# A change to a kernel

A Trainium2 kernel in Tile for eight cores. Each change is traced through the code before it is run; then its result is given, and at the end why.

## The inputs

From the reference program:

~~~python
kernel_name = 'mk_seq_postln_d1_jaxref_r4_8a79c0'
~~~

The reference program's inputs, by name, type and shape, before any split over the cores:

~~~text
L0_attn_hidden_states: bfloat16 [8, 1024, 256]
L0_attn_w_in: bfloat16 [1024, 256]
L0_attn_w_conv: bfloat16 [512, 1, 4]
L0_attn_w_xproj: bfloat16 [96, 512]
L0_attn_w_dt: bfloat16 [512, 64]
L0_attn_b_dt: bfloat16 [512]
L0_attn_A_log: bfloat16 [512, 16]
L0_attn_D: bfloat16 [512]
L0_attn_w_out: bfloat16 [256, 512]
L0_ffn_W_qkv: bfloat16 [256, 768]
L0_ffn_b_qkv: bfloat16 [768]
L0_ffn_W_gate: bfloat16 [256, 8]
L0_ffn_b_gate: bfloat16 [8]
L0_ffn_W_experts: bfloat16 [8, 256, 256]
L0_ffn_b_experts: bfloat16 [8, 256]
~~~

## The kernel

This version passes the check below. Parts that the changes do not touch are left out, as marked.

~~~python
from contextlib import ExitStack
from concourse import mybir
AL = mybir.AluOpType
AF = mybir.ActivationFunctionType
AX = mybir.AxisListType
BF = mybir.dt.bfloat16
F32 = mybir.dt.float32
ET = mybir.EngineType
L = 1024
T = 128
NT = L // T
NS = 16
SAFE = 70.0
EPS = 1e-5
def input_shard_spec():
    return {"L0_attn_hidden_states": (("core_a", "core_b", "hbm"), None, None)}
class Threads:
    def __init__(self):
        self.slot = 0
        self.live = []
    def add(self, gen, prio):
        self.live.append([prio, self.slot, gen])
        self.live.sort(key=lambda t: t[0])
    def run(self, budget):
        for t in list(self.live):
            while budget > 0 and t[1] <= self.slot:
                try:
                    wait, cost = next(t[2])
                except StopIteration:
                    self.live.remove(t)
                    break
                t[1] = self.slot + wait
                budget -= cost
        self.slot += 1
def kernel(tc, ins, outs):
    with tc.manual_schedule(engines={ET.PE, ET.Activation, ET.DVE, ET.Pool}):
        body(tc, ins, outs)
def body(tc, ins, outs):
    nc = tc.nc
    out = outs[0]
    V, S, G, PE = nc.vector, nc.scalar, nc.gpsimd, nc.tensor
# ... lines 42 to 48 left out
    combd = nc.dram_tensor("combd", [NT, 8 * T], BF)
    cdram = nc.dram_tensor("cdram", [NT, NS * T], BF)
    with ExitStack() as st:
# ... lines 52 to 54 left out
        WM = stm.enter_context(tc.sbuf_pool(name="mamba", bufs=2, side="right"))
# ... lines 56 to 60 left out
        def big(name="big"):
            return psA.tile([128, 1024], F32, tag="big", name=name)
        def dbxt(name="dbx"):
            return psB.tile([128, 512], F32, tag="dbx", name=name)
        def yt(name="y"):
            return psC.tile([128, 512], F32, tag="y", name=name)
        def pvt(name="pv"):
            return psC.tile([128, 512], F32, tag="pv", name=name)
        wcb = P0.tile([128, 4, 4], BF, name="wcb")
        nc.sync.dma_start(out=wcb[:], in_=w_conv[:, :, :].rearrange("(b p) o k -> p b (o k)", p=128))
        wi = P0.tile([128, 8, 256], BF, name="wi")
        wiv = w_in[:, :].rearrange("(b p) h -> p b h", p=128)
        nc.scalar.dma_start(out=wi[:, 0:4], in_=wiv[:, 0:4])
        xs = P1.tile([128, 8, 256], BF, name="xs")
        xv = x_in[0].rearrange("(b p) h -> p b h", p=128)
        nc.sync.dma_start(out=xs[:, 0:2], in_=xv[:, 0:2])
        alog = P0.tile([128, 4, 16], BF, name="alog")
        nc.scalar.dma_start(out=alog[:], in_=A_log[:, :].rearrange("(b p) n -> p b n", p=128))
        wx = P0.tile([96, 512], BF, name="wx")
# ... lines 80 to 82 left out
        wdt = P0.tile([128, 4, 64], BF, name="wdt")
        nc.sync.dma_start(out=wdt[:], in_=w_dt[:, :].rearrange("(b p) r -> p b r", p=128))
        bdtb = P0.tile([128, 4], BF, name="bdtb")
        db = P0.tile([128, 4], BF, name="db")
# ... lines 87 to 91 left out
        wo = P0.tile([128, 2, 512], BF, name="wo")
        nc.sync.dma_start(out=wo[:], in_=w_out[:, :].rearrange("(b p) d -> p b d", p=128))
        wq = P0.tile([128, 2, 512], BF, name="wq")
        nc.sync.dma_start(out=wq[:], in_=W_qkv[:, 0:512].rearrange("(b p) d -> p b d", p=128))
        wvg = P1.tile([128, 2, 264], BF, name="wvg")
        bvg = P1.tile([1, 264], BF, name="bvg")
        bqk = P0.tile([128, 8], BF, name="bqk")
        ident = P1.tile([128, 128], BF, name="ident")
        V.memset(ident[:], 1.0)
        G.affine_select(out=ident[:], in_=ident[:], pattern=[[-1, 128]], compare_op=AL.is_equal,
                        fill=0.0, base=0, channel_multiplier=1)
        wqk = P1.tile([128, 2, 2, NS, 32], BF, name="wqk")
        V.memset(wqk[:].rearrange("p a b c d -> p (a b c d)").bitcast(F32), 0.0)
        for _ in range(7):
# ... lines 106 to 108 left out
        xT = P0.tile([128, 2, L + 4], BF, name="xT")
        V.memset(xT[:, :, 0:3], 0.0)
        V.memset(bqk[:], 0.0)
        neghalf = P1.tile([128, 2], F32, name="neghalf")
        V.memset(neghalf[:], -0.5)
        ones1 = P1.tile([1, 128], BF, name="ones1")
# ... lines 115 to 124 left out
        Apos = P1.tile([128, 4, 16], F32, name="Apos")
        S.activation(out=Apos[:], in_=alog[:], func=AF.Exp)
        Ad = WM.tile([128, 4, NS, 128], BF, name="Ad", bufs=1)
        def make_Ad(b):
            G.affine_select(out=Ad[:, b], in_=Apos[:, b, :].unsqueeze(2).to_broadcast([128, NS, 128]),
                            pattern=[[0, NS], [-1, 128]], compare_op=AL.is_equal, fill=0.0, base=0, channel_multiplier=1)
        make_Ad(0)
        dconv = P0.tile([128, 4, 4, 128], BF, name="dconv")
# ... lines 133 to 135 left out
        vaug = P1.tile([128, 8, NS, 32], BF, name="vaug")
        def load_xT(b0, nb):
            ps = big("xTp")
            for hb in range(2):
                for i in range(nb):
                    PE.matmul(out=ps[:, hb * 512 + i * 128: hb * 512 + (i + 1) * 128],
                              lhsT=xs[:, b0 + i, hb * 128:(hb + 1) * 128], rhs=ident[:], start=True, stop=True)
            S.copy(out=xT[:, :, 3 + b0 * 128: 3 + (b0 + nb) * 128],
                   in_=ps[:].rearrange("p (h t) -> p h t", h=2)[:, :, 0:nb * 128])
        load_xT(0, 2)
        wf = P0.tile([128, 4, 2, 4, 128], BF, name="wf")
# ... lines 147 to 156 left out
        wxT = P1.tile([128, 4, 96], BF, name="wxT")
# ... lines 158 to 161 left out
        V.tensor_copy(out=wxT[:].rearrange("p b c -> p (b c)"), in_=ps[:, 0:384])
        wdT = P1.tile([64, 512], BF, name="wdT")
# ... lines 164 to 166 left out
        S.copy(out=wdT[:], in_=ps[0:64, 0:512])
        bdt = P1.tile([128, 4], F32, name="bdt")
        dd = P1.tile([128, 4], F32, name="dd")
        ddiag = P1.tile([128, 4, 128], BF, name="ddiag")
        wr = P0.tile([128, 2, 512], BF, name="wr")
        hs = P1.tile([128, 4, L], BF, name="hs")
        gt = P1.tile([128, 4, L], BF, name="gt")
        delta = P1.tile([128, 4, L], BF, name="delta")
        dtT = P1.tile([80, L], BF, name="dtT")
        Btok = P1.tile([128, NT, NS], F32, name="Btok")
        def silu_a(ps, n):
            th = P0.tile([128, 512], F32, tag="th", name="th", bufs=2)
            S.activation(out=th[:, 0:n], in_=ps, func=AF.Tanh)
            return th
        def silu_b(o, th, ps, n):
            V.scalar_tensor_tensor(out=o, in0=th[:, 0:n], scalar=1.0, in1=ps, op0=AL.add, op1=AL.mult)
        def hs_mm(ps, b, t0, n, lo, hi):
            kh = [(k, hb) for k in range(4) for hb in range(2)]
            for i in range(lo, hi):
                k, hb = kh[i]
                PE.matmul(out=ps[:, 0:n], lhsT=wf[:, b, hb, k, :], rhs=xT[:, hb, t0 + k: t0 + k + n],
                          start=(i == 0), stop=(i == 7))
        def g_mm(ps, b, t0, n):
            for hb in range(2):
                PE.matmul(out=ps[:, 0:n], lhsT=wr[:, hb, b * 128:(b + 1) * 128],
                          rhs=xT[:, hb, t0 + 3: t0 + 3 + n], start=(hb == 0), stop=(hb == 1))
# ... lines 193 to 207 left out
        def pre_d(t0, n, b0):
            ps = big("dtp")
            for i in range(2):
                PE.matmul(out=ps[:, i * 512: i * 512 + n], lhsT=wdT[:, (b0 + i) * 128:(b0 + i + 1) * 128],
                          rhs=dtT[0:64, t0:t0 + n], start=True, stop=True)
            for i in range(2):
                S.activation(out=delta[:, b0 + i, t0:t0 + n], in_=ps[:, i * 512: i * 512 + n], func=AF.Softplus,
                             bias=bdt[:, b0 + i:b0 + i + 1])
# ... lines 216 to 242 left out
                        def pend(b=b, t1=t1, m=m, tg=tg, pg=pg):
                            silu_b(gt[:, b, t1:t1 + m], tg, pg[:, 0:m], m)
# ... lines 245 to 253 left out
        zl = P1.tile([128, 4, NS], F32, name="zl")
        x1 = P1.tile([128, 8, 256], BF, name="x1")
        x1T = P1.tile([128, 2, L], BF, name="x1T")
        qk = P1.tile([128, 8, L], BF, name="qk")
        lg = P1.tile([128, 8, 8], F32, name="lg")
        comb = P1.tile([128, 8, 8], F32, name="comb")
        combb = P1.tile([128, 8, 8], BF, name="combb")
        woT = P1.tile([128, 4, 256], BF, name="woT")
        bqf = P1.tile([128, 8], F32, name="bqf")
        nm = P1.tile([128, 32], F32, name="nm")
        blkf = P1.tile([128, 4], F32, name="blkf")
        blk = P1.tile([128, 4], BF, name="blk")
        flag = P1.tile([1, 1], mybir.dt.int32, name="flag")
        def defer(n, fn):
            def gen():
                yield n, 0
                fn()
            g_ = gen()
            next(g_)
            th_.live.append([-1, th_.slot + n, g_])
            th_.live.sort(key=lambda t: t[0])
# ... lines 275 to 277 left out
        def mprep_gen(j):
            t0 = j * T
            while j not in pre_done:
                yield 1, 0
            cb = WM.tile([128, NS, T], BF, tag="cb", name="cb")
            nc.sync.dma_start(out=cb[:].rearrange("p n t -> p (n t)"),
                              in_=cdram[j].unsqueeze(0).to_broadcast([128, NS * T]))
            Bd = WM.tile([128, NS, 128], BF, tag="Bd", name="Bd")
            G.affine_select(out=Bd[:], in_=Btok[:, j, :].unsqueeze(2).to_broadcast([128, NS, 128]),
                            pattern=[[0, NS], [-1, 128]], compare_op=AL.is_equal, fill=0.0, base=0, channel_multiplier=1)
            u = WM.tile([128, 4, T], BF, tag="u", name="u", bufs=1)
            V.tensor_tensor(out=u[:], in0=delta[:, :, t0:t0 + T], in1=hs[:, :, t0:t0 + T], op=AL.mult)
            uT = WM.tile([128, 512], BF, tag="uT", name="uT")
            chunk[j] = (cb, Bd, uT)
            yield 1, 0
            ps = big("uTp")
            for b in range(4):
                PE.matmul(out=ps[:, b * 128:(b + 1) * 128], lhsT=u[:, b, :], rhs=ident[:], start=True, stop=True)
            S.copy(out=uT[:], in_=ps[:, 0:512])
            chunk_ready.add(j)
            yield 1, 250
        steps = [(j, b) for j in range(NT) for b in range(4)]
        NSTEP = len(steps)
        atile, wtile, ztile, zctile, ytile = {}, {}, {}, {}, {}
        def dA(i, h):
            j, b = steps[i]
            if h == 0:
                atile[i] = WM.tile([128, NS, T], F32, tag="a", name="a", bufs=3)
            ps = big("ad")
            for n in range(8):
                PE.matmul(out=ps[:, n * T:(n + 1) * T], lhsT=Ad[:, b, 8 * h + n, :], rhs=delta[:, b, j * T:(j + 1) * T],
                          start=True, stop=True)
            S.activation(out=atile[i][:, 8 * h:8 * h + 8, :].rearrange("p n t -> p (n t)"), in_=ps[:], func=AF.Exp,
                         scale=-1.0)
        def wmem(i):
            j, b = steps[i]
            a = atile[i]
            if j > 0:
                w = WM.tile([128, NS], BF, tag="w", name="w", bufs=3)
                V.tensor_tensor(out=w[:], in0=a[:, :, 0], in1=zl[:, b, :], op=AL.mult)
                wtile[i] = w
            V.memset(a[:, :, 0:1], 0.0)
        dxt = {}
        def dbx(i, q):
            if i >= NSTEP:
                return
            j, b = steps[i]
            cb, Bd, uT = chunk[j]
            dx = dbxt()
            n0 = 4 * q
            PE.matmul(out=dx[:], lhsT=uT[:, b * 128:(b + 1) * 128],
                      rhs=Bd[:, n0:n0 + 4, :].rearrange("p n t -> p (n t)"), start=True, stop=(j == 0))
            if j > 0:
                PE.matmul(out=dx[:].rearrange("p (n t) -> p n t", n=4)[:, :, 0], lhsT=ident[:],
                          rhs=wtile[i][:, n0:n0 + 4], start=False, stop=True)
            dxt[(i, q)] = dx
        def scan(i, q):
            if q == 0:
                ztile[i] = WM.tile([128, NS, T], BF, tag="z", name="z", bufs=2)
            z, a = ztile[i], atile[i]
            V.tensor_tensor_scan(out=z[:, 4 * q:4 * q + 4, :].rearrange("p n t -> p (n t)"),
                                 data0=a[:, 4 * q:4 * q + 4, :].rearrange("p n t -> p (n t)"),
                                 data1=dxt.pop((i, q))[:], initial=0.0, op0=AL.mult, op1=AL.add)
        def zmul(i, h):
            j, b = steps[i]
            zc = WM.tile([128, 8, T], BF, tag="zc", name="zc", bufs=4)
            G.tensor_tensor(out=zc[:], in0=ztile[i][:, 8 * h:8 * h + 8, :], in1=chunk[j][0][:, 8 * h:8 * h + 8, :], op=AL.mult)
            zctile[(i, h)] = zc
        def ysum(i, h):
            j, b = steps[i]
            if b == 0 and h == 0:
                ytile[j] = yt()
            yp = ytile[j][:, b * T:(b + 1) * T]
            if h == 0:
                PE.matmul(out=yp, lhsT=ddiag[:, b, :], rhs=hs[:, b, j * T:(j + 1) * T], start=True, stop=False)
            zc = zctile.pop((i, h))
            for n in range(8):
                PE.matmul(out=yp, lhsT=ident[:], rhs=zc[:, n, :], start=False, stop=(h == 1 and n == 7))
        def ln_stats(r, tag):
            stt = W2.tile([128, 6], F32, tag="bst" + tag, name="bst")
            mv = W2.tile([128, 2], F32, tag="bmv" + tag, name="bmv")
            rs = W2.tile([128, 1], F32, tag="brs" + tag, name="brs")
            V.bn_stats(out=stt[:], in_=r)
            V.bn_aggr(out=mv[:], in_=stt[:])
            G.tensor_scalar(out=rs[:], in0=mv[:, 1:2], scalar1=EPS, scalar2=1.0, op0=AL.add, op1=AL.mult)
            G.tensor_tensor(out=rs[:], in0=rs[:], in1=neghalf[:, 0:1], op=AL.pow)
            return mv, rs
        posted = set()
        def post_gen(j):
            t0 = j * T
            yg = W2.tile([128, 4, T], BF, tag="yg", name="yg")
            V.tensor_tensor(out=yg[:], in0=ytile[j][:].rearrange("p (b t) -> p b t", b=4), in1=gt[:, :, t0:t0 + T], op=AL.mult)
            yield 1, 0
            po = big("po")
            for b in range(4):
                PE.matmul(out=po[:, 0:256], lhsT=yg[:, b, :], rhs=woT[:, b, :], start=(b == 0), stop=(b == 3))
            yield 1, 430
            r = W2.tile([128, 256], F32, tag="r", name="r")
            V.tensor_tensor(out=r[:], in0=po[:, 0:256], in1=xs[:, j, :], op=AL.add)
            mv, rs = ln_stats(r[:], "a")
            yield 5, 0
            V.tensor_scalar(out=x1[:, j, :], in0=r[:], scalar1=mv[:, 0:1], scalar2=rs[:], op0=AL.subtract, op1=AL.mult)
            yield 1, 0
            ps = big("x1Tp")
            for hb in range(2):
                PE.matmul(out=ps[:, hb * 128: (hb + 1) * 128], lhsT=x1[:, j, hb * 128:(hb + 1) * 128], rhs=ident[:],
                          start=True, stop=True)
            S.copy(out=x1T[:, :, t0:t0 + T], in_=ps[:, 0:256].rearrange("p (h t) -> p h t", h=2))
            yield 2, 150
            for qk_ in range(2):
                ps = big("qkp")
                for g in range(4):
                    for kb in range(2):
                        PE.matmul(out=ps[:, g * T:(g + 1) * T],
                                  lhsT=wqk[:, kb, qk_, 4 * g:4 * g + 4, :].rearrange("p h i -> p (h i)"),
                                  rhs=x1T[:, kb, t0:t0 + T], start=(kb == 0), stop=(kb == 1))
                def addb(ps=ps, qk_=qk_):
                    V.tensor_tensor(out=qk[:, 4 * qk_:4 * qk_ + 4, t0:t0 + T],
                                    in0=ps[:, 0:512].rearrange("p (g t) -> p g t", g=4),
                                    in1=bqf[:, 4 * qk_:4 * qk_ + 4].unsqueeze(2).to_broadcast([128, 4, T]), op=AL.add)
                defer(1, addb)
                yield 1, 430
            ps = big("vp")
            for kb in range(2):
                PE.matmul(out=ps[:, 0:264], lhsT=x1T[:, kb, t0:t0 + T], rhs=wvg[:, kb, :], start=(kb == 0), stop=False)
            PE.matmul(out=ps[:, 0:264], lhsT=ones1[:], rhs=bvg[:], start=False, stop=True)
            S.copy(out=vaug[:, j, :, 0:16], in_=ps[:, 0:256].rearrange("p (h d) -> p h d", h=NS))
            defer(1, lambda: V.tensor_copy(out=lg[:, j, :], in_=ps[:, 256:264]))
            posted.add(j)
            yield 2, 350
            sq = W2.tile([128, 8, T], BF, tag="sq", name="sq", bufs=1)
            G.tensor_tensor(out=sq[:], in0=qk[:, :, t0:t0 + T], in1=qk[:, :, t0:t0 + T], op=AL.mult)
            yield 5, 0
            ps = big("sqn")
            for g in range(8):
                PE.matmul(out=ps[:, 4 * g:4 * g + 4], lhsT=sq[:, g, :], rhs=blk[:], start=True, stop=True)
            yield 1, 100
            if j == 0:
                V.tensor_copy(out=nm[:], in_=ps[:, 0:32])
            else:
                V.tensor_tensor(out=nm[:], in0=nm[:], in1=ps[:, 0:32], op=AL.max)
            if j == NT - 1:
                yield 1, 0
                yield from guard_gen()
        def gate(a, b):
            n = b - a
            sh = [128, n, 8]
            m8 = W2.tile([128, 8, 8], F32, tag="m8", name="m8")[:, 0:n]
            e8 = W2.tile([128, 8, 8], F32, tag="e8", name="e8")[:, 0:n]
            mk = W2.tile([128, 8, 8], F32, tag="mk", name="mk")[:, 0:n]
            s8 = W2.tile([128, 8], F32, tag="s8", name="s8")[:, 0:n]
            for i in range(n):
                V.max(out=m8[:, i, :], in_=lg[:, a + i, :])
            V.tensor_tensor(out=e8, in0=lg[:, a:b, :], in1=m8[:, :, 0:1].to_broadcast(sh), op=AL.subtract)
            S.activation(out=e8, in_=e8, func=AF.Exp)
            yield 2, 0
            V.tensor_reduce(out=s8, in_=e8, op=AL.add, axis=AX.X)
            V.reciprocal(out=s8, in_=s8)
            V.tensor_tensor(out=mk, in0=lg[:, a:b, :], in1=m8[:, :, 1:2].to_broadcast(sh), op=AL.is_ge)
            V.tensor_tensor(out=e8, in0=e8, in1=mk, op=AL.mult)
            V.tensor_tensor(out=comb[:, a:b, :], in0=e8, in1=s8.unsqueeze(2).to_broadcast(sh), op=AL.mult)
            V.tensor_copy(out=combb[:, a:b, :], in_=comb[:, a:b, :])
            yield 1, 0
        acco = None
        late = {}
        pending = []
        adone = {}
        def flush():
            while pending:
                pending.pop(0)()
        def job(g, q0, qn, segs, addn):
            groups, cur, used = [], [], 0
            total = sum(n for _, _, n in segs)
            ng = -(-total // 512)
            size = -(-total // (ng * 128)) * 128
            for kb, qa, n in segs:
                while n:
                    m = min(n, size - used)
                    cur.append((kb, qa, m, used))
                    used += m
                    qa += m
                    n -= m
                    if used == size:
                        groups.append((cur, used))
                        cur, used = [], 0
            if cur:
                groups.append((cur, used))
            lastk, firstk = {}, {}
            for grp, _ in groups:
# ... lines 467 to 471 left out
            for gi, (grp, used) in enumerate(groups):
                if any(kb == 7 for kb, _, _, _ in grp) and 7 not in posted:
                    flush()
                    yield from wait_post(7)
                pts = []
                for pr in range(2):
# ... lines 478 to 488 left out
                    pt = W2.tile([128, 2, 512], BF, tag="pt", name="pt", bufs=6)
# ... lines 490 to 492 left out
                def pvmm(gi=gi, grp=grp, pts=pts):
# ... lines 494 to 509 left out
                    def evac():
                        if addn:
                            V.tensor_tensor(out=late["acco"][:, g, q0:q0 + addn], in0=pv[:, 0:addn],
                                            in1=late["acco"][:, g, q0:q0 + addn], op=AL.add)
                        if qn > addn:
                            V.tensor_copy(out=late["acco"][:, g, q0 + addn:q0 + qn], in_=pv[:, addn:qn])
                    if gi == len(groups) - 1:
                        defer(1, evac)
                pending.append(pvmm)
        def stage_jobs(j):
            t = 128 * j
            for part in range(2):
                for g in range(4):
                    if part == 0 and j >= 4:
                        yield ("A", g, 0, 512, [(j, 0, 512)], 512)
                    elif part == 0 and j == 7:
                        pass
                    elif part == 1:
                        q0 = 512 if j >= 4 else 0
                        segs = ([(j, q0, t - q0)] if t > q0 else []) + [(kb, t, 128) for kb in range(j + 1)]
                        yield ("B", g, q0, t + 128 - q0, segs, t - q0)
        def open_late():
            st0.close()
            P9 = st.enter_context(tc.sbuf_pool(name="late", bufs=1))
            late["acco"] = P9.tile([128, 4, L], F32, name="acco")
            late["wex"] = P9.tile([128, 2, 8, 256], BF, name="wex")
            for kb in range(2):
                nc.sync.dma_start(out=late["wex"][:, kb], in_=W_e[:, kb * 128:(kb + 1) * 128, :].rearrange("e p f -> p e f"))
            late["be"] = P9.tile([8, 256], BF, name="be")
            nc.sync.dma_start(out=late["be"][:], in_=b_e[:, :])
            late["accm"] = P9.tile([128, 8, 256], F32, name="accm")
            late["mine"] = P9.tile([128, 8, 256], BF, name="mine")
        def wait_post(j):
            while j not in posted:
                yield 1, 0
        def master():
            yield from pre_gen(256, 384, [(0, 256), (256, 384)])
            yield from pre_gen(640, 384, [(640, 384)])
            open_late()
            yield from wait_post(1)
            for g in range(4):
                yield from job(g, 0, 256, [(0, 0, 256), (1, 0, 256)], 0)
            for j in range(2, 7):
                if j not in posted:
                    flush()
                yield from wait_post(j)
                for _, g, q0, qn, segs, addn in stage_jobs(j):
                    yield from job(g, q0, qn, segs, addn)
            flush()
            while not guarded:
                yield 1, 0
            yield 2, 0
            fallback()
            for g in range(4):
                yield from job(g, 0, 512, [(7, 0, 512)], 512)
            flush()
            defer(2, lambda: adone.update({0: True}))
            for g in range(4):
                yield from job(g, 512, 384, [(7, 512, 384)], 384)
            flush()
            defer(2, lambda: adone.update({1: True}))
            for g in range(4):
                yield from job(g, 896, 128, [(kb, 896, 128) for kb in range(8)], 0)
            flush()
            defer(2, lambda: adone.update({2: True}))
        guarded = []
        def guard_gen():
            nmb = W2.tile([128, 32], BF, tag="nmb", name="nmb", bufs=1)
            V.tensor_scalar(out=nmb[:], in0=nm[:], scalar1=1.02, scalar2=None, op0=AL.mult)
            yield 1, 0
            ps = big("nmT")
            PE.matmul(out=ps[0:32, 0:128], lhsT=nmb[:], rhs=ident[:], start=True, stop=True)
            yield 1, 0
            m32 = W2.tile([32, 1], BF, tag="m32", name="m32", bufs=1)
            V.tensor_reduce(out=m32[:], in_=ps[0:32, 0:128], op=AL.max, axis=AX.X)
            yield 1, 0
            ps = big("nmR")
            PE.matmul(out=ps[0:1, 0:32], lhsT=m32[:], rhs=ident[0:32, 0:32], start=True, stop=True)
            yield 1, 0
            row = W2.tile([1, 32], F32, tag="row", name="row", bufs=1)
            V.tensor_copy(out=row[:], in_=ps[0:1, 0:32])
            V.tensor_tensor(out=row[:, 0:16], in0=row[:, 0:16], in1=row[:, 16:32], op=AL.mult)
            V.tensor_reduce(out=row[:, 16:17], in_=row[:, 0:16], op=AL.max, axis=AX.X)
            V.tensor_scalar(out=row[:, 17:18], in0=row[:, 16:17], scalar1=16.0 * SAFE * SAFE, scalar2=None, op0=AL.is_le)
            V.tensor_copy(out=flag[:], in_=row[:, 17:18])
            guarded.append(1)
            yield 1, 0
        def fallback():
            safe = nc.values_load(flag[0:1, 0:1], min_val=0, max_val=1)
            with tc.If(safe < 1):
                mz = late["PT"].tile([128, 8, 4, 128], BF, name="mz")
                V.memset(mz[:].rearrange("p a b c -> p (a b c)").bitcast(F32), 0.0)
                for qb in range(8):
                    for g in range(4):
                        for s in range(4):
                            sc = big("msc")
                            for h in range(2):
                                PE.matmul(out=sc[:, h * 512:(h + 1) * 512],
                                          lhsT=qk[32 * s:32 * s + 32, g, qb * 128:(qb + 1) * 128],
                                          rhs=qk[32 * s:32 * s + 32, 4 + g, h * 512:(h + 1) * 512], start=True, stop=True,
                                          tile_position=(32 * s, 0), skip_group_check=True)
                            V.tensor_reduce(out=mz[:, qb, g, 32 * s + 16:32 * s + 17], in_=sc[:], op=AL.max, axis=AX.X)
                for qb in range(8):
                    for g in range(4):
                        ps = big("mT")
                        PE.matmul(out=ps[:, 0:128], lhsT=mz[:, qb, g, :], rhs=ident[:], start=True, stop=True)
                        V.tensor_tensor(out=qk[:, g, qb * 128:(qb + 1) * 128], in0=qk[:, g, qb * 128:(qb + 1) * 128],
                                        in1=ps[:, 0:128], op=AL.subtract)
                for g in range(4):
                    for q0, qn in ((0, 512), (512, 384)):
                        pv = pvt("pv")
                        for kb in range(7):
                            for pr in range(2):
                                sc = big("sc")
                                for h in range(2):
                                    s = 2 * pr + h
                                    PE.matmul(out=sc[:, h * 512:h * 512 + qn],
                                              lhsT=qk[32 * s:32 * s + 32, 4 + g, kb * 128:(kb + 1) * 128],
                                              rhs=qk[32 * s:32 * s + 32, g, q0:q0 + qn], start=True, stop=True,
                                              tile_position=(32 * s, 0), skip_group_check=True)
                                pt = W2.tile([128, 2, 512], BF, tag="pt", name="pt", bufs=6)
                                S.activation(out=pt[:, :, 0:qn], in_=sc[:].rearrange("p (h c) -> p h c", h=2)[:, :, 0:qn],
                                             func=AF.Exp, scale=0.25)
                                for h in range(2):
                                    s = 2 * pr + h
                                    PE.matmul(out=pv[32 * s:32 * s + 32, 0:qn], lhsT=vaug[:, kb, 4 * g + s, :],
                                              rhs=pt[:, h, 0:qn], start=(kb == 0), stop=(kb == 6),
                                              tile_position=(0, 32 * s), skip_group_check=True)
                        V.tensor_copy(out=late["acco"][:, g, q0:q0 + qn], in_=pv[:, 0:qn])
        def weights_gen():
            ps = big("wrp")
            for hb in range(2):
                for b in range(4):
                    PE.matmul(out=ps[:, hb * 512 + b * 128: hb * 512 + (b + 1) * 128],
                              lhsT=wi[:, 4 + b, hb * 128:(hb + 1) * 128], rhs=ident[:], start=True, stop=True)
            S.activation(out=wr[:].rearrange("p h d -> p (h d)"), in_=ps[:], func=AF.Copy, scale=0.5)
            yield 4, 430
            ps = big("wop")
            for b in range(4):
                for i in range(2):
                    PE.matmul(out=ps[:, b * 256 + i * 128: b * 256 + (i + 1) * 128], lhsT=wo[:, i, b * 128:(b + 1) * 128],
                              rhs=ident[:], start=True, stop=True)
            S.copy(out=woT[:].rearrange("p b c -> p (b c)"), in_=ps[:])
            yield 2, 430
            for kb in range(2):
                V.tensor_copy(out=wqk[:, kb, :, :, 0:16], in_=wq[:, kb, :].rearrange("p (a h i) -> p a h i", a=2, h=NS))
            yield 1, 0
            ind = P0.tile([128, 1], F32, name="ind")
            V.tensor_reduce(out=ind[:], in_=ident[:].rearrange("p (s i) -> p i s", s=4)[:, 16, :], op=AL.add, axis=AX.X)
            V.tensor_reduce(out=blkf[:], in_=ident[:].rearrange("p (s i) -> p s i", s=4), op=AL.add, axis=AX.X)
            V.tensor_copy(out=blk[:], in_=blkf[:])
            V.tensor_copy(out=bqf[:], in_=bqk[:])
            V.tensor_scalar(out=bqf[:, 4:8], in0=bqf[:, 4:8], scalar1=ind[:], scalar2=None, op0=AL.add)
            yield 1, 0
# ... lines 664 to 670 left out
            def pend(b=b, th=th, ps=ps):
                silu_b(hs[:, b, 0:256], th, ps[:, 0:256], 256)
        pend()
        V.tensor_copy(out=bdt[:], in_=bdtb[:])
# ... lines 675 to 678 left out
        for _ in mprep_gen(0):
            pass
        dA(0, 0)
        dA(0, 1)
        dA(1, 0)
        dA(1, 1)
        wmem(0)
        dbx(0, 0)
        dbx(0, 1)
        V.tensor_copy(out=dd[:], in_=db[:])
        for b in range(4):
            V.tensor_scalar(out=ddiag[:, b, :], in0=ident[:], scalar1=dd[:, b:b + 1], scalar2=None, op0=AL.mult)
        V.memset(vaug[:].rearrange("p a b c -> p (a b c)").bitcast(F32), 0.0)
        V.memset(vaug[:, :, :, 16:17], 1.0)
        make_Ad(2)
        make_Ad(3)
# ... lines 695 to 698 left out
        for i in range(NSTEP):
            for q in range(4):
                if q in (0, 2) and i + 2 < NSTEP:
                    dA(i + 2, q // 2)
                if q == 1 and i + 1 < NSTEP:
                    wmem(i + 1)
                scan(i, q)
                if q == 1:
                    zmul(i, 0)
                    if i >= 1:
                        ysum(i - 1, 0)
                if q == 3:
                    if steps[i][0] < NT - 1:
                        V.tensor_copy(out=zl[:, steps[i][1], :], in_=ztile[i][:, :, T - 1])
                    zmul(i, 1)
                    if i >= 1:
                        ysum(i - 1, 1)
                        if steps[i][1] == 0:
                            th_.add(post_gen(steps[i][0] - 1), 2)
                if q == 1 and steps[i][1] == 1 and 1 <= steps[i][0] < NT - 1:
                    th_.add(mprep_gen(steps[i][0] + 1), 0)
                th_.run(900 if i < 7 else BUDGET)
                if q == 2 and steps[i][1] == 3 and i + 1 < NSTEP:
                    while steps[i + 1][0] not in chunk_ready:
                        th_.run(BUDGET)
                dbx(*((i, q + 2) if q < 2 else (i + 1, q - 2)))
        stm_tiles = None
        ysum(NSTEP - 1, 0)
        ysum(NSTEP - 1, 1)
        def moe_prep(tb):
            cT = PT.tile([8, 128], BF, tag="cT", name="cT", bufs=2)
            pc = dbxt("combT")
            PE.matmul(out=pc[0:8, 0:128], lhsT=combb[:, tb, :], rhs=ident[:], start=True, stop=True)
            yield 1, 0
            V.tensor_copy(out=cT[:], in_=pc[0:8, 0:128])
            nc.sync.dma_start(out=combd[tb].rearrange("(e t) -> e t", e=8), in_=cT[:])
            cB = PT.tile([128, 8, T], BF, tag="cB", name="cB", bufs=2)
            nc.sync.dma_start(out=cB[:].rearrange("p e t -> p (e t)"), in_=combd[tb].unsqueeze(0).to_broadcast([128, 8 * T]))
            xe = PT.tile([128, 2, 8, T], BF, tag="xe", name="xe", bufs=2)
            for hb in range(2):
                G.tensor_tensor(out=xe[:, hb], in0=cB[:],
                                in1=x1T[:, hb, tb * T:(tb + 1) * T].unsqueeze(1).to_broadcast([128, 8, T]), op=AL.mult)
            mprep[tb] = (cT, xe)
            yield 1, 0
        mprep = {}
        def moe_gen(tb):
            cT, xe = mprep.pop(tb)
            ps = dbxt("moep")
            PE.matmul(out=ps[:, 0:256], lhsT=cT[:], rhs=late["be"][:], start=True, stop=False)
            for i in range(16):
                hb, e = divmod(i, 8)
                PE.matmul(out=ps[:, 0:256], lhsT=xe[:, hb, e, :], rhs=late["wex"][:, hb, e, :], start=False, stop=(i == 15))
                if i % 4 == 3:
                    late["moe"] = True
                    yield 1, 0
            V.tensor_tensor(out=late["accm"][:, tb, :], in0=ps[:, 0:256], in1=x1[:, tb, :], op=AL.add)
        def fin_gen(a, b):
            n = b - a
            ab = PT.tile([128, n, 4, T], BF, name=f"ab{a}")
            r = PT.tile([128, n, 256], F32, name=f"r{a}")
            st6 = PT.tile([128, n, 6], F32, name=f"st{a}")
            mv = PT.tile([128, n, 2], F32, name=f"mv{a}")
            rs = PT.tile([128, n], F32, name=f"rs{a}")
            rc = PT.tile([128, n, NS], F32, name=f"rc{a}")
            for i in range(n):
                V.tensor_copy(out=ab[:, i], in_=late["acco"][:, :, (a + i) * T:(a + i + 1) * T])
            yield 2, 0
            for i in range(n):
                ps = dbxt("ftp")
                for g in range(4):
                    PE.matmul(out=ps[:, g * 128:(g + 1) * 128], lhsT=ab[:, i, g, :], rhs=ident[:], start=True, stop=True)
                yield 1, 0
                pv4 = ps[:].rearrange("p (h c) -> p h c", c=32)
                V.reciprocal(out=rc[:, i], in_=pv4[:, :, 16])
                V.tensor_tensor(out=r[:, i].rearrange("p (h d) -> p h d", d=16), in0=pv4[:, :, 0:16],
                                in1=rc[:, i].unsqueeze(2).to_broadcast([128, NS, 16]), op=AL.mult)
            while moed[0] < b:
                yield 1, 0
            V.tensor_tensor(out=r[:], in0=r[:], in1=late["accm"][:, a:b, :], op=AL.add)
            for i in range(n):
                V.bn_stats(out=st6[:, i], in_=r[:, i])
            for i in range(n):
                V.bn_aggr(out=mv[:, i], in_=st6[:, i])
            G.tensor_scalar(out=rs[:], in0=mv[:, :, 1], scalar1=EPS, scalar2=1.0, op0=AL.add, op1=AL.mult)
            G.tensor_tensor(out=rs[:], in0=rs[:], in1=neghalf[:, 0:1].to_broadcast([128, n]), op=AL.pow)
            yield 2, 0
            for i in range(n):
                V.tensor_scalar(out=late["mine"][:, a + i, :], in0=r[:, i], scalar1=mv[:, i, 0:1], scalar2=rs[:, i:i + 1],
                                op0=AL.subtract, op1=AL.mult)
        moed = [0]
        pieces = [(0, 4), (4, 7), (7, 8)]
        stm.close()
        PT = st.enter_context(tc.sbuf_pool(name="recv", bufs=1, side="right"))
        late["PT"] = PT
        every = [PT.tile([128, 8, (b - a) * 256], BF, name=f"every{q}") for q, (a, b) in enumerate(pieces)]
        with tc.collective(replica_groups=[list(range(8))], shared_outs=[e[:] for e in every], sems=len(pieces)) as cc:
            def send(q):
                a, b = pieces[q]
                cc.remote_dma_broadcast_einops(every[q][:], late["mine"][:, a:b].rearrange("p i c -> p (i c)"),
                                               remote_sem=cc.sems[q], repeat="R p f -> S p R f")
            late["tail"] = True
            def fin_thread():
                for q, (a, b) in enumerate(pieces):
                    while q not in adone:
                        yield 1, 0
                    yield from fin_gen(a, b)
                    send(q)
                    yield 1, 0
            def moe_thread():
                yield from gate(0, 7)
                for tb in range(2):
                    yield from moe_prep(tb)
                yield 4, 0
                for tb in range(NT):
                    yield from moe_gen(tb)
                    moed[0] = tb + 1
                    if tb + 2 == 7:
                        while 7 not in posted:
                            yield 1, 0
                        yield 2, 0
                        yield from gate(7, 8)
                    if tb + 2 < NT:
                        yield from moe_prep(tb + 2)
                    yield 1, 0
            th_.add(post_gen(7), 1)
            th_.add(moe_thread(), 10)
            th_.add(fin_thread(), 11)
            while th_.live:
                late["moe"] = False
                th_.run(1000)
                if not late["moe"] and 2 not in adone:
                    wps = dbxt("warm")
                    for _ in range(1):
                        PE.matmul(out=wps[:], lhsT=ident[:], rhs=wqk[:, 0].rearrange("p a b c -> p (a b c)")[:, 0:512],
                                  start=True, stop=True)
            for q in range(len(pieces)):
                cc.wait_inc(cc.sems[q], 16, acquire=[every[q][:]])
        ov = out[:, :, :].rearrange("r (b p) h -> p r b h", p=128)
        for q, (a, b) in enumerate(pieces):
            for tb in range(a, b):
                nc.sync.dma_start(
                    out=ov[:, :, tb, :], in_=every[q][:, :, (tb - a) * 256:(tb - a + 1) * 256])
BUDGET = 500
~~~

## The check

Each version is built for the chip and then run in the instruction-level simulator with its race detector on. The run must end, and the outputs must be finite and agree with the reference within bounds. A version can fail by a data race, a semaphore race, a deadlock, NaN or inf, wrong values, a read of memory that it has not written, or a refusal by the build. The simulator fills memory that was never written with NaN and refuses most reads of bytes that still belong to an earlier tile. Tile gives a tile its slot at its first write; tiles of one tag take their slots in the order in which the code first writes them, while other ready work may be reordered; a deadlock over slots is found when the kernel is built. The race detector takes semaphore waits and drains, with what follows from them, as order. Queue order serves between TensorE's matmuls and transposes, except in the row-tile case below; on another engine it does not order a compute instruction's write after an earlier compute instruction's read, whatever the distance. It also counts as data races, when nothing orders them, two engines on one PSUM bank and 32-partition quadrant, reads included; two matmuls from different row tiles of one tiling mode into one bank and quadrant; and two Pool instructions in which different Q7 cores both read or both write the same 16 partitions, the cores being counted from each operand's start partition. A wait on an engine's compute instruction covers its earlier compute instructions. Most reads of SBUF or PSUM bytes last written under another tensor's name are refused, padding included.

## Change 1, to the kernel above

~~~diff
--- before.py
+++ after.py
@@ -316,7 +316,8 @@
                 w = WM.tile([128, NS], BF, tag="w", name="w", bufs=3)
                 V.tensor_tensor(out=w[:], in0=a[:, :, 0], in1=zl[:, b, :], op=AL.mult)
                 wtile[i] = w
-            V.memset(a[:, :, 0:1], 0.0)
+        def wzero(i):
+            V.memset(atile[i][:, :, 0:1], 0.0)
         dxt = {}
         def dbx(i, q):
             if i >= NSTEP:
@@ -365,6 +366,7 @@
         posted = set()
         def post_gen(j):
             t0 = j * T
+            yield 1, 0
             yg = W2.tile([128, 4, T], BF, tag="yg", name="yg")
             V.tensor_tensor(out=yg[:], in0=ytile[j][:].rearrange("p (b t) -> p b t", b=4), in1=gt[:, :, t0:t0 + T], op=AL.mult)
             yield 1, 0
@@ -375,7 +377,7 @@
             r = W2.tile([128, 256], F32, tag="r", name="r")
             V.tensor_tensor(out=r[:], in0=po[:, 0:256], in1=xs[:, j, :], op=AL.add)
             mv, rs = ln_stats(r[:], "a")
-            yield 5, 0
+            yield (5 if j < NT - 1 else 2), 0
             V.tensor_scalar(out=x1[:, j, :], in0=r[:], scalar1=mv[:, 0:1], scalar2=rs[:], op0=AL.subtract, op1=AL.mult)
             yield 1, 0
             ps = big("x1Tp")
@@ -406,8 +408,8 @@
             posted.add(j)
             yield 2, 350
             sq = W2.tile([128, 8, T], BF, tag="sq", name="sq", bufs=1)
-            G.tensor_tensor(out=sq[:], in0=qk[:, :, t0:t0 + T], in1=qk[:, :, t0:t0 + T], op=AL.mult)
-            yield 5, 0
+            S.activation(out=sq[:], in_=qk[:, :, t0:t0 + T], func=AF.Square)
+            yield 2, 0
             ps = big("sqn")
             for g in range(8):
                 PE.matmul(out=ps[:, 4 * g:4 * g + 4], lhsT=sq[:, g, :], rhs=blk[:], start=True, stop=True)
@@ -417,7 +419,6 @@
             else:
                 V.tensor_tensor(out=nm[:], in0=nm[:], in1=ps[:, 0:32], op=AL.max)
             if j == NT - 1:
-                yield 1, 0
                 yield from guard_gen()
         def gate(a, b):
             n = b - a
@@ -549,23 +550,29 @@
             yield from wait_post(1)
             for g in range(4):
                 yield from job(g, 0, 256, [(0, 0, 256), (1, 0, 256)], 0)
-            for j in range(2, 7):
+            for j in range(2, 6):
                 if j not in posted:
                     flush()
                 yield from wait_post(j)
                 for _, g, q0, qn, segs, addn in stage_jobs(j):
                     yield from job(g, q0, qn, segs, addn)
-            flush()
-            while not guarded:
-                yield 1, 0
-            yield 2, 0
-            fallback()
+            if 6 not in posted:
+                flush()
+            yield from wait_post(6)
+            for g in range(4):
+                yield from job(g, 0, 512, [(6, 0, 512)], 512)
+            def jobB(g):
+                yield from job(g, 512, 384, [(kb, 768, 128) for kb in range(8)] + [(6, 512, 256), (7, 512, 256)], 256)
+            yield from jobB(0)
+            if 7 not in posted:
+                flush()
+            yield from wait_post(7)
             for g in range(4):
                 yield from job(g, 0, 512, [(7, 0, 512)], 512)
             flush()
             defer(2, lambda: adone.update({0: True}))
-            for g in range(4):
-                yield from job(g, 512, 384, [(7, 512, 384)], 384)
+            for g in range(1, 4):
+                yield from jobB(g)
             flush()
             defer(2, lambda: adone.update({1: True}))
             for g in range(4):
@@ -616,26 +623,28 @@
                         V.tensor_tensor(out=qk[:, g, qb * 128:(qb + 1) * 128], in0=qk[:, g, qb * 128:(qb + 1) * 128],
                                         in1=ps[:, 0:128], op=AL.subtract)
                 for g in range(4):
-                    for q0, qn in ((0, 512), (512, 384)):
+                    for q0 in (0, 512):
                         pv = pvt("pv")
-                        for kb in range(7):
+                        for kb in range(8):
                             for pr in range(2):
                                 sc = big("sc")
                                 for h in range(2):
                                     s = 2 * pr + h
-                                    PE.matmul(out=sc[:, h * 512:h * 512 + qn],
+                                    PE.matmul(out=sc[:, h * 512:(h + 1) * 512],
                                               lhsT=qk[32 * s:32 * s + 32, 4 + g, kb * 128:(kb + 1) * 128],
-                                              rhs=qk[32 * s:32 * s + 32, g, q0:q0 + qn], start=True, stop=True,
+                                              rhs=qk[32 * s:32 * s + 32, g, q0:q0 + 512], start=True, stop=True,
                                               tile_position=(32 * s, 0), skip_group_check=True)
                                 pt = W2.tile([128, 2, 512], BF, tag="pt", name="pt", bufs=6)
-                                S.activation(out=pt[:, :, 0:qn], in_=sc[:].rearrange("p (h c) -> p h c", h=2)[:, :, 0:qn],
-                                             func=AF.Exp, scale=0.25)
+                                S.activation(out=pt[:].rearrange("p h c -> p (h c)"), in_=sc[:], func=AF.Exp, scale=0.25)
                                 for h in range(2):
                                     s = 2 * pr + h
-                                    PE.matmul(out=pv[32 * s:32 * s + 32, 0:qn], lhsT=vaug[:, kb, 4 * g + s, :],
-                                              rhs=pt[:, h, 0:qn], start=(kb == 0), stop=(kb == 6),
+                                    PE.matmul(out=pv[32 * s:32 * s + 32, :], lhsT=vaug[:, kb, 4 * g + s, :],
+                                              rhs=pt[:, h, :], start=(kb == 0), stop=(kb == 7),
                                               tile_position=(0, 32 * s), skip_group_check=True)
-                        V.tensor_copy(out=late["acco"][:, g, q0:q0 + qn], in_=pv[:, 0:qn])
+                        V.tensor_copy(out=late["acco"][:, g, q0:q0 + 512], in_=pv[:])
+                for a, b in groups:
+                    for _ in fin_gen(a, b):
+                        pass
         def weights_gen():
             ps = big("wrp")
             for hb in range(2):
@@ -683,6 +692,7 @@
         dA(1, 0)
         dA(1, 1)
         wmem(0)
+        wzero(0)
         dbx(0, 0)
         dbx(0, 1)
         V.tensor_copy(out=dd[:], in_=db[:])
@@ -702,14 +712,16 @@
                     dA(i + 2, q // 2)
                 if q == 1 and i + 1 < NSTEP:
                     wmem(i + 1)
+                if q == 2 and i + 1 < NSTEP:
+                    wzero(i + 1)
                 scan(i, q)
+                if q == 0 and i >= 1 and steps[i - 1][0] < NT - 1:
+                    V.tensor_copy(out=zl[:, steps[i - 1][1], :], in_=ztile[i - 1][:, :, T - 1])
                 if q == 1:
                     zmul(i, 0)
                     if i >= 1:
                         ysum(i - 1, 0)
                 if q == 3:
-                    if steps[i][0] < NT - 1:
-                        V.tensor_copy(out=zl[:, steps[i][1], :], in_=ztile[i][:, :, T - 1])
                     zmul(i, 1)
                     if i >= 1:
                         ysum(i - 1, 1)
@@ -752,14 +764,14 @@
                     late["moe"] = True
                     yield 1, 0
             V.tensor_tensor(out=late["accm"][:, tb, :], in0=ps[:, 0:256], in1=x1[:, tb, :], op=AL.add)
+        ftiles = {}
         def fin_gen(a, b):
             n = b - a
-            ab = PT.tile([128, n, 4, T], BF, name=f"ab{a}")
-            r = PT.tile([128, n, 256], F32, name=f"r{a}")
-            st6 = PT.tile([128, n, 6], F32, name=f"st{a}")
-            mv = PT.tile([128, n, 2], F32, name=f"mv{a}")
-            rs = PT.tile([128, n], F32, name=f"rs{a}")
-            rc = PT.tile([128, n, NS], F32, name=f"rc{a}")
+            if a not in ftiles:
+                ftiles[a] = (PT.tile([128, n, 4, T], BF, name=f"ab{a}"), PT.tile([128, n, 256], F32, name=f"r{a}"),
+                             PT.tile([128, n, 6], F32, name=f"st{a}"), PT.tile([128, n, 2], F32, name=f"mv{a}"),
+                             PT.tile([128, n], F32, name=f"rs{a}"), PT.tile([128, n, NS], F32, name=f"rc{a}"))
+            ab, r, st6, mv, rs, rc = ftiles[a]
             for i in range(n):
                 V.tensor_copy(out=ab[:, i], in_=late["acco"][:, :, (a + i) * T:(a + i + 1) * T])
             yield 2, 0
@@ -786,7 +798,8 @@
                 V.tensor_scalar(out=late["mine"][:, a + i, :], in0=r[:, i], scalar1=mv[:, i, 0:1], scalar2=rs[:, i:i + 1],
                                 op0=AL.subtract, op1=AL.mult)
         moed = [0]
-        pieces = [(0, 4), (4, 7), (7, 8)]
+        groups = [(0, 4), (4, 7), (7, 8)]
+        pieces = [(0, 2), (2, 4), (4, 6), (6, 8)]
         stm.close()
         PT = st.enter_context(tc.sbuf_pool(name="recv", bufs=1, side="right"))
         late["PT"] = PT
@@ -798,11 +811,10 @@
                                                remote_sem=cc.sems[q], repeat="R p f -> S p R f")
             late["tail"] = True
             def fin_thread():
-                for q, (a, b) in enumerate(pieces):
+                for q, (a, b) in enumerate(groups):
                     while q not in adone:
                         yield 1, 0
                     yield from fin_gen(a, b)
-                    send(q)
                     yield 1, 0
             def moe_thread():
                 yield from gate(0, 7)
@@ -828,9 +840,11 @@
                 th_.run(1000)
                 if not late["moe"] and 2 not in adone:
                     wps = dbxt("warm")
-                    for _ in range(1):
-                        PE.matmul(out=wps[:], lhsT=ident[:], rhs=wqk[:, 0].rearrange("p a b c -> p (a b c)")[:, 0:512],
-                                  start=True, stop=True)
+                    PE.matmul(out=wps[:], lhsT=ident[:], rhs=wqk[:, 0].rearrange("p a b c -> p (a b c)")[:, 0:512],
+                              start=True, stop=True)
+            fallback()
+            for q in range(len(pieces)):
+                send(q)
             for q in range(len(pieces)):
                 cc.wait_inc(cc.sems[q], 16, acquire=[every[q][:]])
         ov = out[:, :, :].rearrange("r (b p) h -> p r b h", p=128)
~~~

### Trace

1. Hunks in order.
 - `wmem` loses its memset; new `wzero(i)` zeroes column 0 of `atile[i]` (tag `a`, bufs 3).
 - `post_gen` gains a first `yield 1, 0`; the pause after `ln_stats` becomes 2 for j = 7.
 - `sq` moves from Pool to a ScalarE Square; the pause becomes 2; one yield before `guard_gen` goes.
 - `master`: stage loop ends at 5; stage 6 and part of stage 7 become `jobB`; the guard wait and `fallback()` leave.
 - `fallback`: 8 key blocks, 512-wide queries, then `fin_gen` per group.
 - `wzero(0)` in the prologue, `wzero(i + 1)` at q = 2; the `zl` copy moves to q = 0 of the next step.
 - `fin_gen` keeps tiles in `ftiles`; `groups` and four `pieces`; sends go after the thread loop and `fallback()`.
 - The warm-up matmul loses a one-trip loop.

2. Does a scan see column 0 before it is zeroed? `wmem(i+1)` reads `a[:, :, 0]` at q=1 of step i, `wzero(i+1)` follows at q=2, and `scan(i+1, 0)` comes at q=0 of step i+1. For i=0 the prologue zeroes it, and for i=31 both guards stop. `dA(i+1, ·)` wrote the tile at step i-1. Tile orders the VectorE read and the later write. Closed.

3. Is `zl` fresh? `wmem(i+1)` needs the state of step i-3, now copied at q=0 of step i-2, before q=1 of step i. At i=28 step 27 (j=6) is copied; at i=29 step 28 (j=7) is skipped. Tag `z` has 2 slots: step i+1 reuses the slot of i-1, whose copy was issued at step i. Closed.

4. Is the later `yg` a slot cycle? `post_gen(j)` is added at i=4(j+1), q=3; `yg` now comes at q=0 of the next step, and `ysum(…, 0)` first writes the next `y` tile at q=1. Even one `y` slot is served if the thread gets budget. The preceding `post_gen` at that slot is at its 100-unit `sqn`, leaving 400 of 500. Nothing printed starves it.

5. Is Square legal? ScalarE reads bf16 SBUF and writes bf16 SBUF; the Trainium skill lists Square among the activation functions. `sq` is read by the matmuls two slots later in code order. Closed.

6. Does `jobB` cover every key and query pair? `segs` total 8·128+256+256 = 1536, so `ng`=3 and `size`=512: kb 0–3 at 768, kb 4–7 at 768, then (6,512,256) and (7,512,256). Queries 512–767 had kb 0–5 from stages 4 and 5, and 768–895 get all eight here. `addn`=256 adds columns 0–255 and copies 256–383. The column groups run one after the other, so a `first_mm` of the second cannot harm the finished first. The group holding kb 7 waits through `wait_post(7)`. The start flags are computed in left-out lines (`firstk`, `lastk`).

7. Does the moved `fallback` meet unwritten data? All threads are finished, `flag` is written by `guard_gen`, `moed[0]` is 8, and `vaug` has block 7. `groups` is bound in `body` before the call. The If already stood inside the collective, since `post_gen(7)` is added there. PT sizes: `every` is 16+12+4 = 32 KiB per partition before and 4·8 = 32 KiB after. `ftiles` avoids a second tile under the same name. `acco` columns 0–1023 are all written. Closed.

8. Do the sends agree? Each piece is 2·256 = 512 columns, `every[q]` is [128, 8, 512], four semaphores are made, and each wait is 16. `mine` rows 0–7 are written by the three groups before the loop over `send`. Closed.

9. Does the new first yield in `post_gen` disturb a reader outside the thread? `gate(0, 7)` reads `lg[:, 0..6, :]`, and `moe_thread` calls it with no `wait_post`. Count slots from S, the run at i=28, q=3, where `post_gen(6)` is added. Runs at i=29, 30, 31 are S+1 to S+12; the first tail run is S+13.
 Before: yg S, po S+1, r S+2, x1 S+7, x1T S+8, qk S+10 and S+11, v S+12. `defer(1, …lg…)` then fires at S+13 with priority -1, ahead of `moe_thread` at priority 10 in the same run. It was met with no slot to spare.

10. After: yg S+1, po S+2, r S+3, x1 S+8 (the 5 stays for j=6), x1T S+9, qk S+11 and S+12, v S+13. The `lg` copy for j=6 is deferred to S+14. At S+13 `live` in priority order gives `post_gen(7)` (only its new yield, cost 0), `post_gen(6)` (cost 350), then `moe_thread`, whose t[1] is S+13. Budget 1000-350 = 650 remains. If it reaches `moe_thread`, `V.max(out=m8[:, 6, :], in_=lg[:, 6, :])` is issued before any write to `lg[:, 6, :]`; no dependency can repair that, because the write is later in code order, and DVE is under `manual_schedule`.

11. Can something in between spend 650? `master` sits in the list with a left-out priority, and `job`'s yields are in left-out lines. At S+13 block 6 has just been posted, so `master` has work. A zero-wait yield of several hundred units would push the budget to zero, delay `gate` to S+14 and hide the fault; a one-slot wait of about 430 units would leave some. `late["tail"]`, and the warm-up matmul placed only when `late["moe"]` is unset, suggest MoE work interleaved slot by slot with attention in the tail, which needs budget left over.

12. Is the post-7 gate similarly exposed? `gate(7, 8)` waits for `7 in posted` and then `yield 2, 0`, while the `lg` copy comes one slot after posting. Closed.

13. Weighing. `wzero`, `zl`, `jobB`, the sends and `fallback` trace clean. The one new exposure is `lg[:, 6, :]`, read by an unguarded `gate(0, 7)` one slot before its deferred first write, whenever `master` leaves budget at the first tail run. The bytes are then unwritten. The forecast is a read of never-written memory, uncertain because `job`'s costs are not printed.

Verdict before the run: it reads memory that it has not written, or goes out of bounds (chance of passing: 42 in 100).

### Result

The version read memory that it had not written, or went out of bounds.

~~~text
concourse.bass_interp.WorkerFailure: Worker process crashed during simulation: 1 (exit code 1), 2 (exit code 1), 3 (exit code 1), 4 (exit code 1), 5 (exit code 1), 6 (exit code 1), 7 (exit code 1), 8 (exit code 1)
Worker 1 raised RuntimeError: Attempt to read data for sbuf tensor lg_242 (id: 44) accessed memory that's uninitialized
(The other workers' errors are in this exception's `raised`, and on stderr.)
~~~

## Trying a fix

Steps 9, 10 and 13 found it: the unwritten `lg_242` is `lg`, whose `lg[:, 6, :]` `gate(0, 7)` reads one slot before the deferred copy. The message gives no column. The gate has to wait for block 6 and one more slot, as `gate(7, 8)` waits already.

~~~diff
--- before.py
+++ after.py
@@ -818,4 +818,6 @@
                     yield 1, 0
             def moe_thread():
+                yield from wait_post(6)
+                yield 1, 0
                 yield from gate(0, 7)
                 for tb in range(2):
~~~

`posted` gains 6 in the slot that defers the copy by 1. The copy then runs at priority -1, ahead of `moe_thread` at 10, so the gate reads written bytes whatever `master` spends. No tile or space is added. The MoE work moves by about one slot against `fin_gen` and the `warm` tiles. A second fault in the changed attention order or in `fallback`, hidden by the early stop, is the larger risk. Chance of passing: 77 in 100.

The patched version passed the check.

The run confirms that the gate now follows the copy of block 6, and no second fault showed; the patched version was not run on a chip. It cures the fault; the gating of blocks 0–5 is now held back with that of block 6. The count in "one more slot, as `gate(7, 8)` waits already" is false: that gate waits two, `yield 2, 0`, after the post.

## Why change 1 failed

Dependencies follow the code's order: here, with both on DVE under `manual_schedule`, a read issued before the write cannot be made to wait for it. The message names only `lg`; that block 6 was the unwritten part follows from the slot count, and the patch that passed bears it out. Before the change the deferred copy fell in the same run as the gate, and its priority -1 put it ahead of `moe_thread`; nothing else protected the read.

A chip would be harmed too: nothing makes the early read wait for the later copy, so the gate would use whatever those bytes held, and block 6 would get wrong expert weights.

The trace in hindsight. The forecast was right, and steps 9 and 10 decided it; their slots hold when recounted. The result settles the doubt of step 11 about the budget: the gate did run before the copy. That step rested on the left-out yields of `job` and on `master`'s unseen priority; step 6 left the start flags to left-out lines. Step 4's "leaving 400 of 500" also ignores `master`, whose share is not printed. The clean findings of steps 2 to 8 agree with the patched version, which keeps those lines and passed, though nothing printed shows that the run took the `tc.If` arm of `fallback` in step 7; the wait of step 12 stays there for block 7, and block 6 gets one of its own. Step 1 is loose: of stage 6 only the queries from 512 on go to `jobB`, while queries 0–511 keep a plain `job`.

To carry over. When a yield is added to a cooperative thread that emits instructions, recount the slot of each deferred write against every reader in another thread. A flag that is set before the deferred write runs, as `posted` is, protects a reader only if the reader also lets the write's slot come. Here there was no slot to spare, and one added yield was enough.
